# A change to a kernel

A Trainium2 kernel in raw Bass. Each change is traced through the code before it is run; then its result is given, and at the end why.

## The inputs

From the reference program:

~~~python
kernel_name = 'mk_prb_d1_jaxref_r4_5bc7a8'
_drawn_inputs = setup_inputs
def setup_inputs(seed: int=0):
    np.random.seed(seed)
    _w = jnp.asarray
    def _L0_attn_setup():
        import jax, jax.numpy as jnp
        import numpy as np
        D_MODEL = 256
        N_HEADS = 16
        D_HEAD = D_MODEL // N_HEADS
        WIN = 64
        NEG_INF = -1e+30
        def _band_mask(nb: int):
            ti = jnp.arange(WIN)[:, None]
            tj = jnp.arange(2 * WIN)[None, :]
            base = (tj >= ti + 1) & (tj <= ti + WIN)
            first = base & (tj >= WIN)
            rest = jnp.broadcast_to(base, (nb - 1, WIN, 2 * WIN))
            return jnp.concatenate([first[None], rest], axis=0)
        key = jax.random.key(seed)
        k1, k2, k3 = jax.random.split(key, 3)
        B, L = (4, 1024)
        x = jax.random.normal(k1, (B, L, D_MODEL), dtype=jnp.float32)
        w_qkv = jax.random.normal(k2, (D_MODEL, 3 * D_MODEL), dtype=jnp.float32) * (1.0 / np.sqrt(D_MODEL))
        w_out = jax.random.normal(k3, (D_MODEL, D_MODEL), dtype=jnp.float32) * (1.0 / np.sqrt(D_MODEL))
        return {'x': x, 'w_qkv': w_qkv, 'w_out': w_out}
    _L0_attn_in = _L0_attn_setup()
    def _L0_ffn_setup():
        import jax, jax.numpy as jnp
        import numpy as np
        E = 8
        K = 2
        CAP_FACTOR = 1.0
        key = jax.random.key(seed)
        k0, k1, k2, k3 = jax.random.split(key, 4)
        B, S, M, H = (4, 512, 256, 1024)
        x = jax.random.normal(k0, (B, S, M), jnp.float32)
        wg = jax.random.normal(k1, (M, E), jnp.float32) * 0.02
        w1 = jax.random.normal(k2, (E, M, H), jnp.float32) * 0.02
        b1 = jnp.zeros((E, H), jnp.float32)
        w2 = jax.random.normal(k3, (E, H, M), jnp.float32) * 0.02
        b2 = jnp.zeros((E, M), jnp.float32)
        return {'x': x, 'wg': wg, 'w1': w1, 'b1': b1, 'w2': w2, 'b2': b2}
    _L0_ffn_in = _L0_ffn_setup()
    _d = {'L0_attn_x': _L0_attn_in['x'], 'L0_attn_w_qkv': _L0_attn_in['w_qkv'], 'L0_attn_w_out': _L0_attn_in['w_out'], 'L0_ffn_wg': _L0_ffn_in['wg'], 'L0_ffn_w1': _L0_ffn_in['w1'], 'L0_ffn_b1': _L0_ffn_in['b1'], 'L0_ffn_w2': _L0_ffn_in['w2'], 'L0_ffn_b2': _L0_ffn_in['b2']}
    _x0 = _d['L0_attn_x']
    _d['L0_attn_x'] = jax.random.normal(jax.random.fold_in(jax.random.key(seed), 1), (4, 1024, 256), dtype=_x0.dtype)
    del _x0
    return _d
def setup_inputs(seed=0):
    import zlib
    import numpy as np
    out = dict(_drawn_inputs(seed))
    spreads = {'L0_ffn_b1': (0.0, 0.1), 'L0_ffn_b2': (0.0, 0.1)}
    factors = {}
    for name, (base, spread) in spreads.items():
        noise = np.random.default_rng([zlib.crc32(name.encode()), seed]).standard_normal(out[name].shape)
        drawn = base * np.exp(spread * noise) if base else spread * noise
        out[name] = jnp.asarray(drawn.astype(out[name].dtype))
    for name, factor in factors.items():
        out[name] = (out[name] * factor).astype(out[name].dtype)
    return out
~~~

## The kernel

This version passes the check below. Parts that the changes do not touch are left out, as marked.

~~~python
import concourse.bass as bass
from concourse import mybir
from contextlib import ExitStack
fp32 = mybir.dt.float32
fp32r = mybir.dt.float32r
bf16 = mybir.dt.bfloat16
u32 = mybir.dt.uint32
i32 = mybir.dt.int32
ALU = mybir.AluOpType
ACT = mybir.ActivationFunctionType
AX = mybir.AxisListType
P = 128
B, L, D = 4, 1024, 256
N = B * L
KD = D // P
NT = N // P
E, K, H = 8, 2, 1024
CAP = K * N // E
HC = H // P
ST = CAP // P
HALF = CAP // 2
NH, DH, WIN = 16, 16, 64
# ... lines 23 to 39 left out
def norm_phase(nc, m, x, xn_dram, wg, b1):
    G, C = 4, 4
    TURNS = NT // (G * C)
    ctx = ExitStack()
    with ctx:
        sb = lambda n, s, d: ctx.enter_context(nc.sbuf_tensor(n, s, d))
        sem = lambda n: ctx.enter_context(nc.semaphore(n))
        ps = lambda n: ctx.enter_context(nc.psum_tensor(n, [P, 512], fp32))
# ... lines 48 to 63 left out
        consts, made, chain = sem("n_consts"), sem("n_made"), sem("n_chain")
# ... lines 65 to 72 left out
        def normalise(eng, i, c, tiles):
            for j in tiles:
                eng.tensor_scalar(xnb[c][:, i * G + j, :], xin[c][:, i * G + j, :], mean[:, c, j:j + 1], rstd[:, c, j:j + 1],
                                  ALU.subtract, ALU.mult).then_inc(norm_done[c], 1)
# ... lines 77 to 89 left out
        def _(pool):
            pool.memset(m.eye[:, :], 0.0).then_inc(made, 1)
            pool.wait_ge(made, 1)
            pool.affine_select(out=m.eye[:, :], in_=m.eye[:, :], compare_op=ALU.not_equal, fill=1.0,
                               base=0, pattern=[[-1, P]], channel_multiplier=1).then_inc(consts, 1)
# ... lines 95 to 100 left out
            for sign in (1, -1):
                pool.wait_ge(made, n)
                for first in range(2):
                    for s in range(2):
                        part = m.mask[s * WIN:(s + 1) * WIN, first, :]
                        pool.affine_select(out=part, in_=part, compare_op=ALU.is_ge, fill=NEG,
                                           base=-1 if sign == 1 else WIN, pattern=[[sign, 2 * WIN]],
                                           channel_multiplier=-sign).then_inc(made, 1)
# ... lines 109 to 112 left out
        def _(dve):
            LINKS = 3 * C
            def link(ins, value):
                ins.then_inc(chain, 1)
                dve.wait_ge(chain, value)
            def statistics(i, c):
                dve.wait_ge(x_in[i * C + c], 16)
                for j in range(G):
                    ins = dve.bn_stats(stats[:, c, j, :], xin[c][:, i * G + j, :])
                n = i * LINKS + 3 * c
                link(ins, n + 1)
                even = lambda k: stats[:, c, :, k]
                dve.tensor_tensor(total[:, c, :], even(1), even(4), ALU.add)
                dve.tensor_tensor(gap[:, c, :], even(1), even(4), ALU.subtract)
                link(dve.tensor_tensor(spread[:, c, :], even(2), even(5), ALU.add), n + 2)
                dve.tensor_scalar(mean[:, c, :], total[:, c, :], 0.5, None, ALU.mult)
                link(dve.scalar_tensor_tensor(gap2[:, c, :], gap[:, c, :], 0.25, gap[:, c, :], ALU.mult, ALU.mult),
                     n + 3)
                dve.scalar_tensor_tensor(var[:, c, :], spread[:, c, :], 1.0 / D, gap2[:, c, :], ALU.mult, ALU.add)\
                    .then_inc(var_done, 1)
            def finish(i, c):
                dve.wait_ge(std_done, i * C + c + 1)
                dve.reciprocal(rstd[:, c, :], std[:, c, :]).then_inc(rstd_done, 1)
                dve.wait_ge(rstd_done, i * C + c + 1)
                normalise(dve, i, c, range(G - 1))
            dve.memset(eps[:, :], EPS).then_inc(consts, 1)
            dve.memset(psL[:, :], 0.0).then_inc(consts, 1)
# ... lines 140 to 144 left out
            dve.wait_ge(consts, 3)
            for s in range(2):
                dve.tensor_reduce(m.parity[:, s:s + 1],
                                  m.eye[:, :].rearrange("p (g s d) -> p s g d", s=2, d=DH)[:, s], AX.XY, ALU.add)
            dve.wait_ge(b1_t, 1)
            dve.tensor_copy(m.b1T[:, :], psB[:, 0:E * HC])
        @block.scalar
        def _(act):
            act.dma_start(wgs[:, :, :], wg.rearrange("(k p) e -> p k e", p=P)).then_inc(wg_in, 16)
            act.dma_start(raw_b1[:, :], b1.rearrange("e (c p) -> (e c) p", p=P)).then_inc(w_in, 16)
            act.sem_inc(xT_done, 4)
            act.sem_inc(lT_copied, 1)
            act.sem_inc(l_copied, 1)
            act.wait_ge(consts, 3)
            def roots(i, c):
                act.wait_ge(var_done, i * C + c + 1)
                act.activation(std[:, c, :], var[:, c, :], ACT.Sqrt, bias=eps[:, 0:1]).then_inc(std_done, 1)
            def logits_out(i):
                act.wait_ge(lT_done, i + 2)
                act.activation(lT[:, :], psL[:, :], ACT.Copy).then_inc(lT_copied, 1)
            def logits_in(i):
                act.wait_ge(l_done, i + 1)
                act.activation(m.logits[:, i * C * G:(i + 1) * C * G, :].rearrange("p (c j) e -> p j c e", c=C),
                               psX[:, :].rearrange("p (j c r) -> p j c r", j=G, c=C)[:, :, :, 0:E],
                               ACT.Copy).then_inc(l_copied, 1)
            roots(0, 0)
            for n in range(TURNS * C):
                i, c = n // C, n % C
                if n + 1 < TURNS * C:
                    roots((n + 1) // C, (n + 1) % C)
                if c == 0 and i:
                    logits_out(i - 1)
                for k in range(KD):
                    act.wait_ge(t_done, (i + 1) * TD + c * KD + k + 1)
                    act.activation(xT[:, c, k, :], psT[c % 2 * 2 + k][:, :], ACT.Copy).then_inc(xT_done, 1)
                if c == 1 and i:
                    logits_in(i - 1)
            logits_out(TURNS - 1)
            logits_in(TURNS - 1)
        @block.tensor
        def _(pe):
            pe.sem_inc(t_done, TD)
            pe.sem_inc(lT_done, 1)
            pe.wait_ge(consts, 3)
            pe.wait_ge(wg_in, 16)
            for i in range(TURNS):
                for c in range(C):
                    pe.wait_ge(norm_done[c], G * (i + 1))
                    pe.wait_ge(xT_done, i * TD + KD * (c + 1))
                    for k in range(KD):
                        for j in range(G):
                            last = pe.transpose(psT[c % 2 * 2 + k][:, j * P:(j + 1) * P],
                                                xnb[c][:, i * G + j, k * P:(k + 1) * P], m.eye[:, :])
                        last.then_inc(t_done, 1)
                pe.wait_ge(xT_done, 4 + (i + 1) * TD)
                pe.wait_ge(lT_copied, i + 1)
                for k in range(KD):
                    for c in range(C):
                        last = pe.matmul(psL[32 * c:32 * c + E, :], wgs[:, k, :], xT[:, c, k, :],
                                         start=(k == 0), stop=(k == KD - 1))
                last.then_inc(lT_done, 1)
                pe.wait_ge(lT_copied, i + 2)
                pe.wait_ge(l_copied, i + 1)
                for j in range(G):
                    last = pe.transpose(psX[:, j * P:(j + 1) * P], lT[:, j * P:(j + 1) * P], m.eye[:, :])
                last.then_inc(l_done, 1)
            pe.wait_ge(w_in, 16)
            pe.transpose(psB[:, 0:E * HC], raw_b1[:, :], m.eye[0:E * HC, 0:E * HC]).then_inc(b1_t, 1)
def route_phase(nc, m, xn_dram, w_qkv, w_out, w1, w2, b2):
    C = K * NT
    ctx = ExitStack()
    with ctx:
        sb = lambda n, s, d: ctx.enter_context(nc.sbuf_tensor(n, s, d))
        sem = lambda n: ctx.enter_context(nc.semaphore(n))
# ... lines 219 to 245 stand in the diff
        tabp = sb("r_tabp", [P, E * ST], fp32)
        pre_ps, tot_ps, tab_ps = ps("r_pre"), ps("r_tot"), ps("r_tab")
        UT, UL = L // 2 // P, L // 2
        xTh, xTl = sb("r_xTh", [P, KD, UL], fp32r), sb("r_xTl", [P, KD, UL], fp32r)
        psA = [ps(f"r_psA{i}") for i in range(2)]
        xnr_in, x_high, x_low = sem("r_xnr_in"), sem("r_x_high"), sem("r_x_low")
        item_done, item_free = sem("r_item_done"), sem("r_item_free")
        consts = sem("r_consts")
        chain = sem("r_chain")
        sh_done = sem("r_sh_done")
        ex_done = sem("r_ex_done")
# ... lines 257 to 267 stand in the diff
        @block.sync
        def _(sp):
            sp.dma_start(m.xnr[:, :, :], xn_dram.rearrange("(t p) d -> p t d", p=P)[:, 0:UT, :]).then_inc(xnr_in, 16)
            sp.dma_start(m.raw_qkv[:, :, :], w_qkv.rearrange("(k p) n -> p k n", p=P)).then_inc(w_in[0], 16)
            sp.dma_start(m.raw_out[:, :, :], w_out.rearrange("(k p) n -> p k n", p=P)).then_inc(w_in[1], 16)
            sp.dma_start(m.raw1[:, :, :], w1[0].rearrange("(k p) h -> p k h", p=P)).then_inc(w_in[2], 16)
            sp.dma_start(m.raw2[:, :, :], w2[0].rearrange("(c p) d -> p c d", p=P)).then_inc(late_in, 16)
            for e in range(E):
                sp.dma_start(m.b2b[:, e, :], b2[e:e + 1, :].broadcast_to([P, D])).then_inc(late_in, 16)
            sp.wait_ge(late_in, 16 * (1 + E))
            sp.wait_ge(item_free, 2 * 2 + UT)
            sp.dma_start(m.vs0[0:WIN, 1:UT, :], m.va0[WIN:P, 0:UT - 1, :]).then_inc(m.shift_in, 16)
            sp.dma_start(m.vs0[WIN:P, :, :], m.va0[0:WIN, :, :]).then_inc(m.shift_in, 16)
        @block.gpsimd
        def _(pool):
            pool.memset(m.k0[:, :, 0:WIN], 0.0)
# ... lines 284 to 312 stand in the diff
                act.wait_ge(w_in[i], 16)
                act.activation(high_part[:, :, :], raw[:, :, :], ACT.Copy).then_inc(high, 1)
                if i == 0:
                    for k in range(KD):
                        act.wait_ge(item_done, k + 1)
                        act.activation(xTh[:, k, :], psA[k][:, :], ACT.Copy).then_inc(x_high, 1)
            for n in range(4):
                act.wait_ge(item_done, KD + n + 1)
                if n % 2 == 0:
                    for s in range(2):
                        ins = act.activation(m.q0[:, n // 2, :, s, :],
                                             psA[n % 2][:, :].rearrange("p (n t) -> p n t", t=WIN),
                                             ACT.Copy, scale=m.parity[:, s:s + 1])
                else:
                    ins = act.activation(m.k0[:, n // 2, WIN:WIN + UL], psA[n % 2][:, :], ACT.Copy)
                ins.then_inc(item_free, 1)
            for g in range(C // R):
# ... lines 330 to 335 stand in the diff
                act.activation(m.va0[:, g, :], psA[g % 2][:, 0:D], ACT.Copy).then_inc(item_free, 1)
        @block.tensor
        def _(pe):
            pe.wait_ge(xnr_in, 16)
            for k in range(KD):
# ... lines 341 to 347 stand in the diff
            pe.matmul(tot_ps[:, :], ones[:, :], flat, start=True, stop=True).then_inc(sums_done, 1)
            pe.wait_ge(x_low, KD)
            pe.wait_ge(split, 1)
            for n in range(4):
                if n >= 2:
                    pe.wait_ge(item_free, n - 1)
                w = slice(n % 2 * D + n // 2 * P, n % 2 * D + (n // 2 + 1) * P)
                split_products(pe, psA[n % 2][:, :],
                               [(m.wqkv_h[:, k, w], m.wqkv_l[:, k, w], xTh[:, k, :], xTl[:, k, :])
                                for k in range(KD)]).then_inc(item_done, 1)
            pe.matmul(tab_ps[:, 0:2 * E * ST], zeros[:, :], zeros[:, :], start=True, stop=False)
            for g in range(C // R):
                pe.wait_ge(item_free, 4 + g - 1)
                tile, vc = slice(g * P, (g + 1) * P), slice(2 * D, 3 * D)
                split_products(pe, psA[g % 2][:, 0:D],
                               [(xTh[:, k, tile], xTl[:, k, tile], m.wqkv_h[:, k, vc], m.wqkv_l[:, k, vc])
                                for k in range(KD)]).then_inc(item_done, 1)
                for part in (hot_b, hot_tile, hot_place):
                    pe.wait_ge(part, g + 1)
                for r in range(R):
                    last = pe.matmul(tab_ps[:, 0:2 * E * ST], ohB[:, g % 2, r, :],
                                     ohV[:, g % 2, r, :, :].rearrange("p a c -> p (a c)"), start=False, stop=False)
                last.then_inc(hot_used, 1)
            pe.matmul(tab_ps[:, 0:2 * E * ST], zeros[:, :], zeros[:, :], start=False, stop=True).then_inc(tab_done, 1)
        @block.vector
        def _(dve):
            count = [0]
            def link(ins):
                count[0] += 1
                ins.then_inc(chain, 1)
# ... lines 378 to 442 stand in the diff
    YR, FR = len(m.y_out), 4
    ctx = ExitStack()
    with ctx:
        sb = lambda n, s, d: ctx.enter_context(nc.sbuf_tensor(n, s, d))
        sem = lambda n: ctx.enter_context(nc.semaphore(n))
        ps = lambda n: ctx.enter_context(nc.psum_tensor(n, [P, 512], fp32))
        raw1, raw2, w1h, w1l = m.raw1, m.raw2, m.w1h, m.w1l
        w2h, w2l = sb("m_w2h", [P, HC, D], fp32r), sb("m_w2l", [P, HC, D], fp32r)
        idx = sb("m_idx", [P, ST], u32)
        xg = [sb(f"m_xg{j}", [P, D], fp32) for j in range(ST)]
        xh, xl = sb("m_xh", [P, KD, CAP], fp32r), sb("m_xl", [P, KD, CAP], fp32r)
        hf = sb("m_hf", [P, FR, HALF], fp32)
        hh, hl = sb("m_hh", [P, 2, HC, HALF], fp32r), sb("m_hl", [P, 2, HC, HALF], fp32r)
        yb = m.yb
        psF = [ps(f"m_psF{i}") for i in range(4)]
        psY = [ps(f"m_psY{i}") for i in range(2)]
        psT = [ps(f"m_psT{i}") for i in range(2)]
        raw1_in, raw2_in, xnr_in = sem("m_raw1_in"), sem("m_raw2_in"), sem("m_xnr_in")
        w1h_done, w1l_done, w2h_done, w2l_done = (sem(f"m_{n}") for n in ("w1h_d", "w1l_d", "w2h_d", "w2l_d"))
        idx_done = sem("m_idx_done")
        xg_in = [sem(f"m_xg_in{j}") for j in range(ST)]
        t_done = sem("m_t_done")
        xh_done, xl_done = sem("m_xh_done"), sem("m_xl_done")
        f_done = sem("m_f_done")
        hh_done, hl_done = sem("m_hh_done"), sem("m_hl_done")
        y_done = sem("m_y_done")
        yb_done = sem("m_yb_done")
        y_out = m.y_out
        U = 2 * HC
        TG = 2 * KD
        EARLY = {3: 0, 5: 1}
        LATE = {3: 2, 5: 3}
        w1v = w1.rearrange("e (k p) h -> p (e k) h", p=P)
        w2v = w2.rearrange("e (c p) d -> p (e c) d", p=P)
        yv = y_dram.rearrange("(s p) d -> p s d", p=P)
        block = ctx.enter_context(nc.Block())
        def experts(eng, body):
            with eng.Fori(0, E - 1) as e:
                body(e, False)
            body(E - 1, True)
        @block.sync
        def _(sp):
            ut = L // 2 // P
            sp.dma_start(m.xnr[:, :, :], xn_dram.rearrange("(t p) d -> p t d", p=P)[:, ut:2 * ut, :])\
                .then_inc(xnr_in, 16)
            sp.sem_inc(raw1_in, 16)
            sp.sem_inc(raw2_in, 16)
            def body(e, last):
                if not last:
                    alone(sp, w1h_done, e + 1)
                    alone(sp, w1l_done, e + 1)
                    sp.dma_start(raw1[:, :, :], w1v[:, bass.ds((e + 1) * KD, KD), :]).then_inc(raw1_in, 16)
                    alone(sp, w2h_done, (e + 1) * HC)
                    alone(sp, w2l_done, (e + 1) * HC)
                    sp.dma_start(raw2[:, :, :], w2v[:, bass.ds((e + 1) * HC, HC), :]).then_inc(raw2_in, 16)
                for s in range(ST):
                    alone(sp, yb_done, e * ST + s + 3)
                    sp.dma_start(yv[:, bass.ds(e * ST + s, 1), :], yb[:, s % YR:s % YR + 1, :]).then_inc(y_out[s % YR], 16)
            experts(sp, body)
            sp.wait_ge(xnr_in, 16)
        @block.gpsimd
        def _(pool):
            def gathers(e, first):
                if not first:
                    alone(pool, t_done, e * TG)
                pool.tensor_copy(idx[:, :], m.token_of[:, bass.ds(e * ST, ST)]).then_inc(idx_done, 1)
                alone(pool, idx_done, e + 1)
                for j in range(ST):
# ... lines 511 to 513 left out
            def split_w2(e, first):
                if not first:
                    alone(pool, y_done, (e + 1) * ST)
                alone(pool, raw2_in, (e + 1) * 16)
                for c in range(HC):
# ... lines 519 to 522 left out
                    pool.tensor_tensor(w2l[:, c, :], raw2[:, c, :], w2h[:, c, :].bitcast(fp32), ALU.subtract)\
# ... lines 524 to 530 left out
        def _(act):
            def w1_high(e):
                act.wait_ge(raw1_in, (e + 1) * 16)
                act.activation(w1h[:, :, :], raw1[:, :, :], ACT.Copy).then_inc(w1h_done, 1)
            def x_high(e, groups):
                for g in groups:
                    act.wait_ge(t_done, e * TG + g + 1)
                    act.activation(xh[:, g % KD, (g // KD) * HALF:(g // KD + 1) * HALF], psT[g % 2][:, :], ACT.Copy)\
# ... lines 539 to 541 left out
            def body(e, last):
                for u in range(U):
# ... lines 544 to 547 left out
                    if u == 0:
                        alone(act, y_done, (e + 1) * ST)
# ... lines 550 to 558 left out
        def _(dve):
            def w1_low(e):
                dve.wait_ge(w1h_done, e + 1)
                dve.tensor_tensor(w1l[:, :, :], raw1[:, :, :], w1h[:, :, :].bitcast(fp32), ALU.subtract)\
                    .then_inc(w1l_done, 1)
            def x_low(e, groups):
                for g in groups:
                    k, half = g % KD, g // KD
                    dve.wait_ge(xh_done, e * TG + g + 1)
                    dve.tensor_tensor(xl[:, k, half * HALF:(half + 1) * HALF], psT[g % 2][:, :],
                                      xh[:, k, half * HALF:(half + 1) * HALF].bitcast(fp32), ALU.subtract)\
                        .then_inc(xl_done, 1)
            def y_row(e, s):
                dve.wait_ge(y_done, (e + 1) * ST + s + 1)
                dve.wait_ge(y_out[s % YR], 16 * (ST // YR * e + s // YR + 1))
                dve.tensor_tensor(yb[:, s % YR:s % YR + 1, :], psY[s % 2][:, 0:D].unsqueeze(1),
                                  m.b2b[:, bass.ds(e, 1), :], ALU.add).then_inc(yb_done, 1)
# ... lines 576 to 581 left out
            def body(e, last):
                for u in range(U):
                    dve.wait_ge(hh_done, e * U + u + 1)
                    dve.tensor_tensor(hl[:, u // HC, u % HC, :], hf[:, u % FR, :],
                                      hh[:, u // HC, u % HC, :].bitcast(fp32), ALU.subtract).then_inc(hl_done, 1)
                    if u in LATE:
                        x_low(e, (LATE[u],))
                for s in range(ST):
# ... lines 590 to 596 left out
        def _(pe):
            def transposes(e, groups):
                for g in groups:
                    k, half = g % KD, g // KD
                    pe.wait_ge(xl_done, e * TG + g + 1)
                    for j in range(ST // 2):
                        if k == 0:
                            pe.wait_ge(xg_in[half * ST // 2 + j], (e + 1) * 16)
                        last = pe.transpose(psT[g % 2][:, j * P:(j + 1) * P],
                                            xg[half * ST // 2 + j][:, k * P:(k + 1) * P], m.eye[:, :])
                    last.then_inc(t_done, 1)
            pe.sem_inc(xl_done, 2)
            pe.sem_inc(y_done, ST)
            transposes(0, range(KD))
            def body(e, last):
                pe.wait_ge(w1h_done, e + 1)
                pe.wait_ge(w1l_done, e + 1)
                for u in range(U):
# ... lines 615 to 618 left out
                    cols = slice(half * HALF, (half + 1) * HALF)
                    split_products(pe, psF[u % 4][:, :],
                                   [(w1h[:, k, c * P:(c + 1) * P], w1l[:, k, c * P:(c + 1) * P],
                                     xh[:, k, cols], xl[:, k, cols]) for k in range(KD)]).then_inc(f_done, 1)
# ... lines 623 to 626 left out
                for s in range(ST):
                    half, j = s // (ST // 2), s % (ST // 2)
                    if j == 0:
                        pe.wait_ge(hl_done, e * U + FR + HC * (half + 1))
                    pe.wait_ge(yb_done, e * ST + s + 1)
# ... lines 632 to 637 left out
def attention_phase(nc, m, x, xn_dram, y_dram, out):
    UT = L // 2 // P
    UL = UT * P
    UB = UL // WIN
    BLK = 4
# ... lines 643 to 657 left out
    for i, (kind, _) in enumerate(ITEMS):
# ... lines 659 to 664 left out
    PR, PTR, YG = 8, 8, 4
    GRP = 4
    ctx = ExitStack()
    with ctx:
        sb = lambda n, s, d: ctx.enter_context(nc.sbuf_tensor(n, s, d))
        sem = lambda n: ctx.enter_context(nc.semaphore(n))
        ps = lambda n: ctx.enter_context(nc.psum_tensor(n, [P, 512], fp32))
# ... lines 672 to 688 left out
        idx = [sb(f"a_idx{u}", [P, K, UT], u32) for u in range(2)]
# ... lines 690 to 703 left out
        o_even, o_free, o_high, o_low = (sem(f"a_o_{n}") for n in ("even", "free", "high", "low"))
# ... lines 705 to 739 left out
        def o_cols(parts, g):
            i = g // GRP % (STEPS // GRP)
            cols = slice((i % 2) * BLK * WIN, (i % 2 + 1) * BLK * WIN)
            return parts[g // STEPS % 2][:, i // 2, cols].rearrange("p (n t) -> p n t", n=BLK)
# ... lines 744 to 783 left out
        def _(pool):
            slots = m.slots[:, :].rearrange("p (k t) -> p k t", k=K)
            pool.tensor_copy(idx[0][:, :, :], slots[:, :, 0:UT]).then_inc(idx_done, 1)
            for r in range(len(m.y_out)):
                pool.wait_ge(m.y_out[r], 16 * (E * ST // len(m.y_out) + 1))
            def body(b, first, last):
                for t in range(BS):
                    u, s, r = t // STEPS, t % STEPS, t % PR
                    alone(pool, rsum_done, b * BS + t + 1)
                    for j in range(BLK):
                        e = pr[:, r, j, :]
                        pool.tensor_scalar(e, e, rsum[:, r, j:j + 1], 0.0, ALU.mult, ALU.add).then_inc(norm_done, 1)
                    if s == 0:
                        alone(pool, idx_done, b * 2 + u + 1)
                    if s % 2 == 0:
                        i = s // 2
                        if not (first and u == 0 and i < YG):
                            alone(pool, acc, (b * 2 + u) * K * UT + i - YG + 1)
                        pool.indirect_dma_start(yg[i % YG][:, :], None, y_dram,
                                                bass.IndirectOffsetOnAxis(ap=idx[u][:, i % K, i // K:i // K + 1],
                                                                          axis=0)).then_inc(yg_in[i % YG], 16)
                    if s == STEPS // 2 and not (last and u == 1):
                        pool.tensor_copy(idx[1 - u][:, :, :],
                                         slots[:, :, bass.ds(b * 2 * UT + (u + 1) * UT, UT)]).then_inc(idx_done, 1)
            batches(pool, body, lambda b: None)
        @block.scalar
        def _(act):
            def read_item(kind, j, u, n, bank):
# ... lines 812 to 814 left out
                if kind == "x":
                    act.activation(xTh[:, j, :], psA[bank][:, :], ACT.Copy).then_inc(x_high, 1)
                elif kind == "q":
                    for s in range(2):
                        ins = act.activation(qz[u][:, j, :, s, :], psA[bank][:, :].rearrange("p (n t) -> p n t", n=UB),
                                             ACT.Copy, scale=parity[:, s:s + 1])
                    ins.then_inc(item_free[bank], 1)
                else:
                    act.activation(va[u][:, j, :], psA[bank][:, 0:D], ACT.Copy).then_inc(item_free[bank], 1)
# ... lines 824 to 826 left out
            def steps(b, ts, first, last):
                for t in ts:
                    g = lagged(t, LAG_O, first)
                    if g is not None and g < BS and g % GRP == GRP - 1:
# ... lines 831 to 834 left out
                        act.activation(of[:, r, :, :], group_out()[:, :, 0, :], ACT.Copy, scale=parity[:, 0:1])\
                            .then_inc(o_even, 1)
                    g = lagged(t, LAG_O + 1, first)
                    if g is not None and g % GRP == GRP - 1:
                        act.wait_ge(o_free, b * (BS // GRP) + g // GRP + 1)
                        act.activation(o_cols(oTh, g), of[:, g // GRP % 2, :, :], ACT.Copy).then_inc(o_high, 1)
# ... lines 841 to 846 left out
                    if t < BS:
                        r = t % PR
                        for j in range(BLK):
                            act.wait_ge(max_done, (b * BS + t) * BLK + j + 1)
                            e = pr[:, r, j, :]
                            act.activation(e, e, ACT.Exp, scale=-1.0, bias=nmax[:, r, j:j + 1],
# ... lines 853 to 856 left out
        def _(dve):
            def read_item(kind, j, u, n, bank, xh_count):
                if kind == "x":
                    dve.wait_ge(x_high, xh_count)
                    dve.tensor_tensor(xTl[:, j, :], psA[bank][:, :], xTh[:, j, :].bitcast(fp32), ALU.subtract)\
# ... lines 862 to 866 left out
            def steps(b, ts, first, last):
                for t in ts:
                    if t < BS:
# ... lines 870 to 873 left out
                        for j in range(BLK):
                            band = 1 if t < STEPS and t // GRP % 2 == 0 and j == 0 else 0
                            dve.tensor_tensor_reduce(
                                out=pr[:, r, j, :], in0=psS[bank_of[t % 4]][:, j * P:(j + 1) * P],
                                in1=m.mask[:, band, :], scale=-(DH ** -0.5), scalar=BIG,
                                op0=ALU.add, op1=ALU.min, accum_out=nmax[:, r, j:j + 1]).then_inc(max_done, 1)
                    g = lagged(t, 1, first)
                    if g is not None and g < BS:
                        dve.wait_ge(exp_done, (b * BS + g + 1) * BLK)
                        dve.reciprocal(rsum[:, g % PR, :], sums[:, g % PR, :]).then_inc(rsum_done, 1)
# ... lines 884 to 890 left out
                    for i, u, kind, j in ended(lagged(t, LAG_I, first), first, last):
                        n = count(b, u, i, first, last)
                        if kind == "o":
                            add_out((1 - u) % 2, j, n, i % 2, (b * 2 + u) * K * UT)
# ... lines 895 to 897 left out
                    if g is not None and g < BS and g % 2 == 0:
                        u, i = g // STEPS % 2, g % STEPS // 2
                        ub = b * 2 + g // STEPS
                        tile, k = i // K, i % K
                        if i == 0:
                            dve.wait_ge(res_in[u], 16 * (b + (g // STEPS + 2) // 2))
                        dve.wait_ge(yg_in[i % YG], 16 * (ub * (K * UT // YG) + i // YG + 1))
                        if k == 1:
                            dve.wait_ge(acc, ub * K * UT + i)
                        dve.scalar_tensor_tensor(res[u][:, tile, :], yg[i % YG][:, :],
                                                 m.gates[:, bass.ds(ub * UT + k * NT + tile, 1)],
                                                 res[u][:, tile, :], ALU.mult, ALU.add).then_inc(acc, 1)
                    g = lagged(t, LAG_O, first)
                    if g is not None and g < BS and g % GRP == GRP - 1:
                        r = g // GRP % 2
                        dve.wait_ge(o_even, b * (BS // GRP) + g // GRP + 1)
                        dve.scalar_tensor_tensor(of[:, r, :, :], group_out()[:, :, 1, :], parity[:, 1:2],
                                                 of[:, r, :, :], ALU.mult, ALU.add).then_inc(o_free, 1)
                    g = lagged(t, LAG_O + 1, first)
                    if g is not None and g % GRP == GRP - 1:
                        dve.wait_ge(o_high, b * (BS // GRP) + g // GRP + 1)
                        dve.tensor_tensor(o_cols(oTl, g), of[:, g // GRP % 2, :, :], o_cols(oTh, g).bitcast(fp32),
                                          ALU.subtract).then_inc(o_low, 1)
            def add_out(u, j, n, bank, sums_before):
                dve.wait_ge(acc, sums_before)
                dve.wait_ge(item_done[bank], n + 1)
                dve.tensor_tensor(res[u][:, j, :], res[u][:, j, :], psA[bank][:, 0:D], ALU.add)\
                    .then_inc(item_free[bank], 1)
            def tail(b):
                steps(b, range(BS, BS + LAG_O + 1), False, True)
                for j in range(UT):
                    add_out(1, j, count(b, 1, NI - UT + j, False, True), j % 2, UNITS * K * UT)
            batches(dve, lambda b, first, last: steps(b, range(BS), first, last), tail)
        @block.tensor
        def _(pe):
            def product(kind, j, u, n, bank, xn_count, o_count, parts):
# ... lines 934 to 943 left out
                tile = slice(j * P, (j + 1) * P)
                for part in parts:
# ... lines 946 to 950 left out
                    w = {"q": slice(j * P, (j + 1) * P), "k": slice(D + j * P, D + (j + 1) * P),
                         "v": slice(2 * D, 3 * D), "o": slice(0, D)}[kind]
# ... lines 953 to 966 left out
            def scores(b, t, first):
# ... lines 968 to 975 left out
                for j in range(BLK):
                    blk = half * BLK + j
                    for i in range(2):
                        c = (s + i) % GRP
                        rows = slice(32 * c, 32 * c + 32)
                        ins = pe.matmul(psS[bank_of[(t + i) % 4]][:, j * P:(j + 1) * P],
                                        qz[u][rows, mt, blk, :, :].rearrange("p s t -> p (s t)"),
                                        kT[u][rows, mt, blk * WIN:blk * WIN + 2 * WIN], start=True, stop=True)
                        if j == BLK - 1:
                            ins.then_inc(s_done, 1)
            def steps(b, ts, first, last):
                for t in ts:
                    g = lagged(t, LAG_T, first)
                    if g is not None and g < BS:
# ... lines 990 to 992 left out
                        for j in range(BLK):
                            ins = pe.transpose(psP[g % 2][:, j * P:(j + 1) * P], pr[:, g % PR, j, :], m.eye[:, :])
                        ins.then_inc(t_done[g % 2], 1)
                    g = lagged(t, LAG_V, first)
                    if g is not None and g < BS and g % GRP == GRP - 1:
# ... lines 998 to 1005 left out
                        for j in range(BLK):
                            blk = half * BLK + j
                            v = (va if blk % 2 else vs)[g // STEPS % 2]
                            for c in range(GRP):
                                heads = slice(mt * P + 32 * c, mt * P + 32 * (c + 1))
                                ins = pe.matmul(psO[32 * c:32 * (c + 1), j * P:(j + 1) * P],
                                                v[:, blk // 2, heads], pT[:, (g - GRP + 1 + c) % PTR, j, :],
                                                start=True, stop=True)
                        ins.then_inc(pv_done, 1)
# ... lines 1015 to 1029 left out
def build(nc, x, w_qkv, w_out, wg, w1, b1, w2, b2, out):
    ctx = ExitStack()
    with ctx:
        sb = lambda n, s, d: ctx.enter_context(nc.sbuf_tensor(n, s, d))
        xn_dram = nc.dram_tensor("xn_scratch", (N, D), fp32, kind="Internal").ap()
        y_dram = nc.dram_tensor("y_scratch", (E * CAP, D), fp32, kind="Internal").ap()
# ... lines 1036 to 1039 left out
        m.logits = sb("logits", [P, NT, E], fp32)
        m.wqkv_h, m.wqkv_l = sb("wqkv_h", [P, KD, 3 * D], fp32r), sb("wqkv_l", [P, KD, 3 * D], fp32r)
        m.wout_h, m.wout_l = sb("wout_h", [P, KD, D], fp32r), sb("wout_l", [P, KD, D], fp32r)
        m.gates = sb("gates", [P, K * NT], fp32)
        m.slots = sb("slots", [P, K * NT], u32)
        m.token_of = sb("token_of", [P, E * ST], u32)
# ... lines 1046 to 1053 left out
        with ExitStack() as inner:
            m.b1T = inner.enter_context(nc.sbuf_tensor("b1T", [P, E * HC], fp32))
            m.b2b = inner.enter_context(nc.sbuf_tensor("b2b", [P, E, D], fp32))
            m.raw1 = inner.enter_context(nc.sbuf_tensor("raw1", [P, KD, H], fp32))
            m.raw2 = inner.enter_context(nc.sbuf_tensor("raw2", [P, HC, D], fp32))
            m.w1h = inner.enter_context(nc.sbuf_tensor("w1h", [P, KD, H], fp32r))
            m.w1l = inner.enter_context(nc.sbuf_tensor("w1l", [P, KD, H], fp32r))
# ... lines 1061 to 1069 left out
def kernel(**inputs):
# ... lines 1071 to 1076 left out
    for name in _INS:
        a = _np.ascontiguousarray(inputs[name])
        arrays[f"in_{name}"] = a
        args.append(nc.dram_tensor(f"in_{name}", a.shape, _mybir.dt.from_np(a.dtype), kind="ExternalInput").ap())
# ... lines 1081 to 1084 left out
~~~

## The check

Each version is built for the chip and then run in the instruction-level simulator with its race detector on. The run must end, and the outputs must be finite and agree with the reference within bounds. A version can fail by a data race, a semaphore race, a deadlock, NaN or inf, wrong values, a read of memory that it has not written, or a refusal by the build. The simulator fills memory that was never written with NaN and refuses most reads of bytes that still belong to an earlier tile.

## Change 1, to the kernel above

~~~diff
--- before.py
+++ after.py
@@ -219,27 +219,24 @@
         ps = lambda n: ctx.enter_context(nc.psum_tensor(n, [P, 512], fp32))
         t8 = lambda n: sb(n, [P, NT, E], fp32)
         tc = lambda n, d=fp32: sb(n, [P, C], d)
-        shifted, ex, score, tmp, tmp2 = t8("r_sh"), t8("r_ex"), t8("r_sc"), t8("r_t"), t8("r_t2")
-        red = sb("r_red", [P, NT], fp32)
+        shifted, ex, rest, tmp, tmp2 = t8("r_sh"), t8("r_ex"), t8("r_rest"), t8("r_t"), t8("r_t2")
+        warm = sb("r_warm", [P, 1], fp32)
+        top, second, den = (sb(f"r_{n}", [P, NT], fp32) for n in ("top", "second", "den"))
+        eid8 = sb("r_eid8", [P, K, NT], fp32)
         topv = sb("r_topv", [P, K, NT], fp32)
-        den = sb("r_den", [P, NT], fp32)
-        OH = sb("r_OH", [P, E, C], fp32)
         OHb = sb("r_OHb", [P, E, C], bf16)
         cum = sb("r_cum", [P, E, C], fp32)
         pos8 = sb("r_pos8", [P, E, C], fp32)
-        ones_c = tc("r_ones")
-        eid, pos, valid, kept, slotf, dslot = tc("r_eid"), tc("r_pos"), tc("r_valid"), tc("r_kept"), tc("r_slotf"), tc("r_ds")
-        dint, aint, bint = tc("r_di", i32), tc("r_ai", i32), tc("r_bi", i32)
-        af, bf = tc("r_af", bf16), tc("r_bf", bf16)
+        keep = sb("r_keep", [P, E, C], fp32)
+        pos, valid, kept, over, base = tc("r_pos"), tc("r_valid"), tc("r_kept"), tc("r_over"), tc("r_base")
+        dint, abint, abf = tc("r_di", i32), sb("r_abi", [P, 2, C], i32), sb("r_abf", [P, 2, C], fp32)
         tri = sb("r_tri", [P, P], bf16)
         ones = sb("r_onesb", [P, P], bf16)
         zeros = sb("r_zeros", [P, P], bf16)
-        iota_e = sb("r_iota_e", [P, E], fp32)
         iota_e8 = sb("r_iota_e8", [P, E], fp32)
         iota_p = sb("r_iota_p", [P, 1], fp32)
-        iota_t = sb("r_iota_t", [P, K, NT], bf16)
         iota_b = sb("r_iota_b", [P, P], bf16)
-        R = 16
+        R, PT = 16, 11
         ohB = sb("r_ohB", [P, 2, R, P], bf16)
         ohA = sb("r_ohA", [P, 2, R, E * ST], bf16)
         ohV = sb("r_ohV", [P, 2, R, 2, E * ST], bf16)
@@ -257,11 +254,13 @@
         oh_done = sem("r_oh_done")
         sums_done = sem("r_sums")
         hot_a, hot_b, hot_tile, hot_place = (sem(f"r_hot_{n}") for n in ("a", "b", "tile", "place"))
+        low0 = sem("r_low0")
         w_in, late_in = [sem(f"r_w_in{i}") for i in range(3)], sem("r_late_in")
         high, split = sem("r_high"), sem("r_split")
         hot_used = sem("r_hot_used")
         tab_done = sem("r_tab_done")
         block = ctx.enter_context(nc.Block())
+        CONSTS = 7
         assert C // R == UT
         wide = lambda t, g, n: t[:, g * R:(g + 1) * R].unsqueeze(2).broadcast_to([P, R, n])
         to_split = [(m.raw_qkv, m.wqkv_h, m.wqkv_l), (m.raw_out, m.wout_h, m.wout_l), (m.raw1, m.w1h, m.w1l)]
@@ -284,29 +283,36 @@
             pool.memset(m.vs0[0:WIN, 0, :], 0.0)
             pool.memset(zeros[:, :], 0.0).then_inc(consts, 1)
             pool.memset(ones[:, :], 1.0).then_inc(consts, 1)
-            pool.memset(ones_c[:, :], 1.0).then_inc(consts, 1)
+            pool.memset(keep[:, :, 1:C], 1.0)
+            pool.memset(keep[:, :, 0:1], 0.0).then_inc(consts, 1)
             pool.wait_ge(consts, 3)
-            pool.affine_select(out=tri[:, :], in_=ones[:, :], compare_op=ALU.is_gt, fill=0.0, base=0,
+            pool.affine_select(out=tri[:, :], in_=zeros[:, :], compare_op=ALU.is_gt, fill=-1.0, base=0,
                                pattern=[[1, P]], channel_multiplier=-1).then_inc(consts, 1)
             it = dict(allow_small_or_imprecise_dtypes=True)
-            pool.iota(iota_e[:, :], pattern=[[1, E]], base=0, channel_multiplier=0, **it).then_inc(consts, 1)
             pool.iota(iota_e8[:, :], pattern=[[1, E]], base=-E, channel_multiplier=0, **it).then_inc(consts, 1)
             pool.iota(iota_p[:, :], pattern=[[1, 1]], base=0, channel_multiplier=1, **it).then_inc(consts, 1)
-            pool.iota(iota_t[:, :, :], pattern=[[0, K], [1, NT]], base=0, channel_multiplier=0, **it).then_inc(consts, 1)
             pool.iota(iota_b[:, :], pattern=[[1, P]], base=0, channel_multiplier=0, **it).then_inc(consts, 1)
-            for i, (raw, high_part, low_part) in enumerate(to_split):
+            for i, (raw, high_part, low_part) in enumerate(to_split[0:2]):
                 pool.wait_ge(high, i + 1)
-                pool.tensor_tensor(low_part[:, :, :], raw[:, :, :], high_part[:, :, :].bitcast(fp32), ALU.subtract)\
-                    .then_inc(split, 1)
+                n = raw.shape[2] // 2
+                for k in range(KD):
+                    for h in range(2):
+                        cols = slice(h * n, (h + 1) * n)
+                        ins = pool.tensor_tensor(low_part[:, k, cols], raw[:, k, cols],
+                                                 high_part[:, k, cols].bitcast(fp32), ALU.subtract)
+                ins.then_inc(split, 1)
             for g in range(C // R):
                 pool.wait_ge(hot_a, g + 1)
                 if g >= 2:
                     pool.wait_ge(hot_used, g - 1)
-                pool.tensor_tensor(ohV[:, g % 2, :, 0, :], ohA[:, g % 2, :, :],
-                                   wide(iota_t[:, :, :].rearrange("p k t -> p (k t)"), g, E * ST), ALU.mult)\
-                    .then_inc(hot_tile, 1)
+                for r in range(PT):
+                    ins = pool.tensor_scalar(ohV[:, g % 2, r, 0, :], ohA[:, g % 2, r, :], float((g * R + r) % NT), 0.0,
+                                             ALU.mult, ALU.add)
+                ins.then_inc(hot_tile, 1)
         @block.scalar
         def _(act):
+            act.wait_ge(consts, 8)
+            act.activation(warm[:, :], iota_p[:, :], ACT.Exp, scale=0.0)
             act.wait_ge(sh_done, 1)
             act.activation(ex[:, :, :], shifted[:, :, :], ACT.Exp).then_inc(ex_done, 1)
             for i, (raw, high_part, _) in enumerate(to_split):
@@ -330,6 +336,8 @@
                 act.wait_ge(hot_a, g + 1)
                 if g >= 2:
                     act.wait_ge(hot_used, g - 1)
+                for r in range(PT, R):
+                    act.activation(ohV[:, g % 2, r, 0, :], ohA[:, g % 2, r, :], ACT.Copy, scale=float((g * R + r) % NT))
                 act.activation(ohV[:, g % 2, :, 1, :], ohA[:, g % 2, :, :], ACT.Copy, scale=iota_p[:, 0:1])\
                     .then_inc(hot_place, 1)
                 act.wait_ge(item_done, KD + 4 + g + 1)
@@ -341,7 +349,7 @@
                 for t in range(UT):
                     last = pe.transpose(psA[k][:, t * P:(t + 1) * P], m.xnr[:, t, k * P:(k + 1) * P], m.eye[:, :])
                 last.then_inc(item_done, 1)
-            pe.wait_ge(consts, 9)
+            pe.wait_ge(consts, CONSTS)
             pe.wait_ge(oh_done, 1)
             flat = OHb[:, :, :].rearrange("p e c -> p (e c)")
             pe.matmul(pre_ps[:, :], tri[:, :], flat, start=True, stop=True)
@@ -378,65 +386,64 @@
                 dve.wait_ge(chain, count[0])
             tokb = lambda t: t.unsqueeze(2).broadcast_to([P, NT, E])
             expb = lambda t: t.unsqueeze(1).broadcast_to([P, NT, E])
-            link(dve.tensor_reduce(red[:, :], m.logits[:, :, :], AX.X, ALU.max))
-            dve.tensor_tensor(shifted[:, :, :], m.logits[:, :, :], tokb(red[:, :]), ALU.subtract).then_inc(sh_done, 1)
+            ids = expb(iota_e8[:, :])
+            hot = lambda k: OHb[:, :, k * NT:(k + 1) * NT].rearrange("p e t -> p t e")
+            link(dve.tensor_reduce(top[:, :], m.logits[:, :, :], AX.X, ALU.max))
+            ins = dve.tensor_tensor(shifted[:, :, :], m.logits[:, :, :], tokb(top[:, :]), ALU.subtract)
+            ins.then_inc(sh_done, 1)
+            dve.wait_ge(sh_done, 1)
+            dve.wait_ge(consts, CONSTS)
+            link(dve.scalar_tensor_tensor(tmp[:, :, :], shifted[:, :, :], 0.0, ids, ALU.is_equal, ALU.mult))
+            link(dve.tensor_reduce(eid8[:, 0, :], tmp[:, :, :], AX.X, ALU.min))
+            link(dve.tensor_tensor(hot(0), ids, tokb(eid8[:, 0, :]), ALU.is_equal))
             dve.wait_ge(ex_done, 1)
-            link(dve.tensor_reduce(red[:, :], ex[:, :, :], AX.X, ALU.add))
-            link(dve.reciprocal(red[:, :], red[:, :]))
-            link(dve.tensor_tensor(score[:, :, :], ex[:, :, :], tokb(red[:, :]), ALU.mult))
-            dve.wait_ge(consts, 9)
-            for k in range(K):
-                link(dve.tensor_reduce(topv[:, k, :], score[:, :, :], AX.X, ALU.max))
-                link(dve.tensor_tensor(tmp[:, :, :], score[:, :, :], tokb(topv[:, k, :]), ALU.is_equal))
-                link(dve.tensor_tensor(tmp2[:, :, :], tmp[:, :, :], expb(iota_e8[:, :]), ALU.mult))
-                link(dve.tensor_reduce(red[:, :], tmp2[:, :, :], AX.X, ALU.min))
-                oh = OH[:, :, k * NT:(k + 1) * NT].rearrange("p e t -> p t e")
-                link(dve.tensor_tensor(oh, expb(iota_e8[:, :]), tokb(red[:, :]), ALU.is_equal))
-                if k == 0:
-                    link(dve.scalar_tensor_tensor(score[:, :, :], oh, -4.0, score[:, :, :], ALU.mult, ALU.add))
-            dve.tensor_copy(OHb[:, :, :], OH[:, :, :]).then_inc(oh_done, 1)
+            link(dve.scalar_tensor_tensor(rest[:, :, :], hot(0), -4.0, ex[:, :, :], ALU.mult, ALU.add))
+            link(dve.tensor_reduce(second[:, :], rest[:, :, :], AX.X, ALU.max))
+            link(dve.tensor_tensor(tmp[:, :, :], rest[:, :, :], tokb(second[:, :]), ALU.is_equal))
+            link(dve.tensor_tensor(tmp2[:, :, :], tmp[:, :, :], ids, ALU.mult))
+            link(dve.tensor_reduce(eid8[:, 1, :], tmp2[:, :, :], AX.X, ALU.min))
+            dve.tensor_tensor(hot(1), ids, tokb(eid8[:, 1, :]), ALU.is_equal).then_inc(oh_done, 1)
+            link(dve.tensor_scalar(den[:, :], second[:, :], 1.0, None, ALU.add))
+            link(dve.reciprocal(topv[:, 0, :], den[:, :]))
+            link(dve.tensor_tensor(topv[:, 1, :], second[:, :], topv[:, 0, :], ALU.mult))
             for k in range(KD):
                 dve.wait_ge(x_high, k + 1)
                 dve.tensor_tensor(xTl[:, k, :], psA[k][:, :], xTh[:, k, :].bitcast(fp32), ALU.subtract)\
                     .then_inc(x_low, 1)
-            link(dve.tensor_tensor(den[:, :], topv[:, 0, :], topv[:, 1, :], ALU.add))
-            link(dve.reciprocal(den[:, :], den[:, :]))
-            link(dve.tensor_tensor(topv[:, :, :], topv[:, :, :], den[:, :].unsqueeze(1).broadcast_to([P, K, NT]),
-                                   ALU.mult))
-            link(dve.tensor_tensor(pos8[:, :, :], OH[:, :, :],
-                                   iota_e[:, :].unsqueeze(2).broadcast_to([P, E, C]), ALU.mult))
-            link(dve.tensor_reduce(eid[:, :], pos8[:, :, :].rearrange("p e c -> p c e"), AX.X, ALU.add))
             dve.wait_ge(sums_done, 1)
-            tot = tot_ps[:, :].rearrange("p (e c) -> p e c", e=E)
-            for e in range(E):
-                ins = dve.tensor_tensor_scan(cum[:, e, :], ones_c[:, :], tot[:, e, :], 0.0, ALU.mult, ALU.add)
-            link(ins)
-            link(dve.tensor_tensor(pos8[:, :, :], cum[:, :, :], tot, ALU.subtract))
-            link(dve.tensor_tensor(cum[:, :, :], pos8[:, :, :],
-                                   pre_ps[:, :].rearrange("p (e c) -> p e c", e=E), ALU.add))
-            link(dve.tensor_tensor(pos8[:, :, :], cum[:, :, :], OH[:, :, :], ALU.mult))
-            link(dve.tensor_reduce(pos[:, :], pos8[:, :, :].rearrange("p e c -> p c e"), AX.X, ALU.add))
-            link(dve.tensor_scalar(valid[:, :], pos[:, :], float(CAP), None, ALU.is_lt))
-            link(dve.tensor_tensor(m.gates[:, :], topv[:, :, :].rearrange("p k t -> p (k t)"), valid[:, :], ALU.mult))
-            link(dve.tensor_tensor(kept[:, :], pos[:, :], valid[:, :], ALU.mult))
-            link(dve.scalar_tensor_tensor(slotf[:, :], eid[:, :], float(CAP), kept[:, :], ALU.mult, ALU.add))
-            link(dve.tensor_copy(m.slots[:, :], slotf[:, :]))
-            link(dve.tensor_scalar(valid[:, :], valid[:, :], -2.0 * E * CAP, 2.0 * E * CAP, ALU.mult, ALU.add))
-            link(dve.tensor_tensor(dslot[:, :], slotf[:, :], valid[:, :], ALU.add))
-            link(dve.tensor_copy(dint[:, :], dslot[:, :]))
-            link(dve.tensor_single_scalar(aint[:, :], dint[:, :], 7, ALU.arith_shift_right))
-            link(dve.tensor_single_scalar(bint[:, :], dint[:, :], P - 1, ALU.bitwise_and))
-            link(dve.tensor_copy(af[:, :], aint[:, :]))
-            link(dve.tensor_copy(bf[:, :], bint[:, :]))
+            flat = lambda t: t.rearrange("p e c -> p (e c)")
+            link(dve.tensor_tensor_scan(flat(cum[:, :, :]), flat(keep[:, :, :]), tot_ps[:, :], 0.0, ALU.mult, ALU.add))
+            link(dve.tensor_tensor(flat(pos8[:, :, :]), flat(cum[:, :, :]), pre_ps[:, :], ALU.add))
+            link(dve.tensor_tensor(cum[:, :, :], pos8[:, :, :], OHb[:, :, :], ALU.mult))
+            link(dve.tensor_reduce(pos[:, :], cum[:, :, :].rearrange("p e c -> p c e"), AX.X, ALU.add))
+            dve.tensor_scalar(over[:, :], pos[:, :], float(CAP), 2.0 * E * CAP, ALU.is_ge, ALU.mult)
+            link(dve.scalar_tensor_tensor(base[:, :], eid8[:, :, :].rearrange("p k t -> p (k t)"), float(CAP), pos[:, :],
+                                          ALU.mult, ALU.add))
+            link(dve.scalar_tensor_tensor(dint[:, :], base[:, :], float(E * CAP), over[:, :], ALU.add, ALU.add))
+            dve.tensor_single_scalar(abint[:, 0, :], dint[:, :], 7, ALU.arith_shift_right)
+            link(dve.tensor_single_scalar(abint[:, 1, :], dint[:, :], P - 1, ALU.bitwise_and))
+            link(dve.tensor_copy(abf[:, :, :], abint[:, :, :]))
             for g in range(C // R):
                 if g >= 2:
                     dve.wait_ge(hot_used, g - 1)
                 dve.tensor_tensor(ohA[:, g % 2, :, :], iota_b[:, 0:E * ST].unsqueeze(1).broadcast_to([P, R, E * ST]),
-                                  wide(af, g, E * ST), ALU.is_equal).then_inc(hot_a, 1)
-                dve.tensor_tensor(ohB[:, g % 2, :, :], iota_b[:, :].unsqueeze(1).broadcast_to([P, R, P]),
-                                  wide(bf, g, P), ALU.is_equal).then_inc(hot_b, 1)
+                                  wide(abf[:, 0, :], g, E * ST), ALU.is_equal).then_inc(hot_a, 1)
+                for r in range(R):
+                    ins = dve.tensor_scalar(ohB[:, g % 2, r, :], iota_b[:, :], abf[:, 1, g * R + r:g * R + r + 1], None,
+                                            ALU.is_equal)
+                ins.then_inc(hot_b, 1)
+            link(dve.tensor_scalar(valid[:, :], pos[:, :], float(CAP), None, ALU.is_lt))
+            dve.tensor_tensor(m.gates[:, :], topv[:, :, :].rearrange("p k t -> p (k t)"), valid[:, :], ALU.mult)
+            link(dve.tensor_tensor(kept[:, :], pos[:, :], valid[:, :], ALU.mult))
+            link(dve.scalar_tensor_tensor(base[:, :], eid8[:, :, :].rearrange("p k t -> p (k t)"), float(CAP), kept[:, :],
+                                          ALU.mult, ALU.add))
+            link(dve.tensor_scalar(m.slots[:, :], base[:, :], float(E * CAP), None, ALU.add))
+            dve.wait_ge(high, 3)
+            dve.tensor_tensor(m.w1l[:, :, :], m.raw1[:, :, :], m.w1h[:, :, :].bitcast(fp32), ALU.subtract)\
+                .then_inc(low0, 1)
             dve.wait_ge(tab_done, 1)
             link(dve.tensor_copy(tabp[:, :], tab_ps[:, E * ST:2 * E * ST]))
+            dve.wait_ge(low0, 1)
             link(dve.scalar_tensor_tensor(m.token_of[:, :], tab_ps[:, 0:E * ST], float(P), tabp[:, :],
                                           ALU.mult, ALU.add))
 def moe_phase(nc, m, xn_dram, w1, w2, y_dram):
~~~

### Trace

1. The hunks in order:
- Declarations: `red`, `score`, `OH`, `ones_c`, `eid`, `slotf`, `dslot`, `aint`, `bint`, `af`, `bf`, `iota_e`, `iota_t` go. `rest`, `warm`, `top`, `second`, `eid8`, `keep`, `over`, `base`, `abint`, `abf` come, with `PT = 11`.
- Semaphores: `low0` is added, and `CONSTS = 7`.
- gpsimd: `ones_c` becomes two memsets of `keep`; `tri` is now 0/-1; two iotas go; `to_split[0:2]` is split in pieces; `ohV[...,0,:]` is written by 11 `tensor_scalar`s per group.
- scalar, head: `act.wait_ge(consts, 8)` and a warm-up Exp into `warm`.
- scalar, loop: rows 11 to 15 of `ohV[...,0,:]` are written on ACT.
- tensor: the wait on `consts` changes from 9 to `CONSTS`.
- vector: top-2, positions, one-hots and slots are rewritten; the w1 low part moves here.

2. Space. N = 4096, NT = 32, C = 64, E = 8. Bytes removed per partition, `score` (1024) apart: `red` 128, `OH` 2048, `ones_c` 256, `eid`/`slotf`/`dslot` 768, `aint`/`bint` 512, `af`/`bf` 256, `iota_e` 32, `iota_t` 128: 4128 in all. Added, `rest` (1024, as large as `score`) apart: `top` and `second` 256, `eid8` 256, `keep` 2048, `over` and `base` 512, `abint` 512, `abf` 512, `warm` 4: 4100 before padding. The total is about level, so no growth worth a sum.

3. Semaphore `r_consts`, counted before. The increments are `zeros` 1, `ones` 2, `ones_c` 3, `tri` 4, `iota_e` 5, `iota_e8` 6, `iota_p` 7, `iota_t` 8, `iota_b` 9. The waits `consts, 9` on PE and DVE matched that.

4. The same semaphore after. `zeros` gives 1, `ones` 2, `pool.memset(keep[:, :, 0:1], 0.0).then_inc(consts, 1)` 3 (the memset of columns 1 to C carries none), `tri` 4, `iota_e8` 5, `iota_p` 6, `iota_b` 7. The pool's own `wait_ge(consts, 3)` is met by the first three. `CONSTS = 7` on PE and DVE equals the final count.

5. ACT's first instruction is now `act.wait_ge(consts, 8)`. Question: does an eighth increment exist? The candidates are all engines of `route_phase`. SP increments `xnr_in`, `w_in`, `late_in`, `m.shift_in`. ACT increments `ex_done`, `high`, `x_high`, `item_free`, `hot_place`. PE increments `item_done`, `sums_done`, `hot_used`, `tab_done`. DVE increments `chain`, `sh_done`, `oh_done`, `x_low`, `hot_a`, `hot_b`, `low0`. None names `consts`. Every line of `route_phase` is either printed or inside a hunk, and the pool's list ends at 7. The name is local, `consts = sem("r_consts")`; `norm_phase` has its own `n_consts`. So the value stops at 7 and the wait for 8 is never met, unless the semaphore began nonzero, which nothing printed suggests and the wait counts from zero elsewhere contradict.

6. What hangs behind it. ACT never reaches `act.wait_ge(sh_done, 1)` or the `Exp` that increments `ex_done`. DVE runs `top`, `shifted`, the link chain, `eid8[:, 0, :]`, `hot(0)`, then stops at `dve.wait_ge(ex_done, 1)`. PE runs the transposes into `psA`, passes `consts` at 7, and stops at `pe.wait_ge(oh_done, 1)`, which DVE increments only after `ex_done`. The pool stops at `pool.wait_ge(high, 1)`, an ACT increment. SP stops at `item_free` 2*2 + UT = 8, also ACT's. All five engines end blocked.

7. Does a race or refusal come sooner? DVE up to the stop: `top` is linked before `shifted` reads it; `shifted` is guarded by `sh_done` 1 before the `scalar_tensor_tensor`; `ids` reads `iota_e8`, whose increment is the fifth, and DVE waits 7, after which no other increment of `consts` remains; `tmp`, `eid8[:, 0, :]` and `hot(0)` are each linked. The count is met only with all seven increments, so it leaves no ambiguity. `tri` reads `zeros` after the wait on 3. These close.

8. The un-incremented `keep[:, :, 1:C]` memset: its reader is the scan, behind `sums_done`. Does the later increment of the neighbouring memset cover it? The Trainium skill's GPSIMD page says consecutive Pool instructions are not a barrier between cores, though each core takes its own partitions of each instruction in turn. The scan is never reached, so the question does not decide.

9. Legality at build. The Pool's `tensor_scalar` pieces read `ohA` and write `ohV`, both SBUF, so the rule that GpSimd has no PSUM access holds. The scan takes one PSUM tensor, `tot_ps`, with `keep` in SBUF; the `pos8` add likewise has one PSUM input, `pre_ps`; the PSUM page's limit of one PSUM tensor input for VectorE is kept. The pointer scalar `abf[:, 1, ...]` is fp32, [P, 1]. `warm` reads `iota_p` with shape [P, 1] on both sides. Nothing here is refused on the printed rules.

10. Values, briefly. `tri` holds -1 where column ≤ partition, so `pre_ps` is minus the count of partitions at or after the column's; added to the inclusive `cum` it gives the exclusive prefix, as the old form did. `keep` zero at column 0 restarts the flattened scan for each expert. `eid8` is e - E, and `float(E * CAP)` puts back the offset. In the one-hots, rows 0 to 10 on Pool and 11 to 15 on ACT cover R = 16, and PE waits for both `hot_tile` and `hot_place`. The DVE split of w1 waits `high, 3`, which ACT would give after `to_split`'s third entry. The values look right, but they are never computed.

11. Weighing. One fault is certain on every schedule: ACT waits for `consts` 8 while its seven increments end at 7, and every other engine then waits on ACT directly or through DVE. No earlier race or build refusal was found in the lines that run before it. The forecast is a hang in `route_phase`.

Verdict before the run: it deadlocks (chance of passing: 3 in 100).

### Result

The version deadlocked.

~~~text
DeadlockException: Deadlock detected!
simulate(): machine quiescent with 42 timeline(s) still parked — deadlock:
  core 0 I-524: parked on SemWait { wait: SyncWait { sync_type: semaphore, id: 138, ant_name: Some("r_item_free"), wait_mode: sem_ge_imm, wait_value: Some(8), wait_reg: None }, receive_overhead_ns: 0 }
  core 0 I-542: parked on SemWait { wait: SyncWait { sync_type: semaphore, id: 154, ant_name: Some("r_high"), wait_mode: sem_ge_imm, wait_value: Some(1), wait_reg: None }, receive_overhead_ns: 35 }
  core 0 I-604: parked on SemWait { wait: SyncWait { sync_type: semaphore, id: 139, ant_name: Some("r_consts"), wait_mode: sem_ge_imm, wait_value: Some(8), wait_reg: None }, receive_overhead_ns: 8 }
[cut]
~~~

## Trying a fix

Step 5 found it: `r_consts` parked on 8 (I-604) is `act.wait_ge(consts, 8)`, against seven increments. Step 6 explains `r_high` on 1 and `r_item_free` on 8; the message is cut after these. ACT needs the reachable count; the other printed waits, 3 and `CONSTS`, already match.

~~~diff
--- before.py
+++ after.py
@@ -312,5 +312,5 @@
         @block.scalar
         def _(act):
-            act.wait_ge(consts, 8)
+            act.wait_ge(consts, CONSTS)
             act.activation(warm[:, :], iota_p[:, :], ACT.Exp, scale=0.0)
             act.wait_ge(sh_done, 1)
~~~

The wait now asks for 7, which the pool reaches without needing ACT, and all seven increments include the one for `iota_p` that the warm-up Exp reads. ACT can then feed `ex_done`, `high` and `item_free`. No buffer or increment is added. The risk is a fault the hang hid: the scan, the one-hots shared by Pool and ACT, or the later w1 low part. Their printed waits and arithmetic agree, so a pass is likely. Chance of passing: 90 in 100.

The patched version passed the check.

The run confirms that a reachable count frees ACT, and that the rest of the change builds and runs to the end in the simulator with outputs within bounds; the patched version was not run on a chip. The patch cures the fault. The warm-up still waits for the pool's constants, including `iota_p`, and no part of the change is given up. No hunk was tested alone.

## Why change 1 failed

The deciding rule comes from the code: a `wait_ge` above the total of increments is never met. The version before the change was protected because ACT had no wait on this semaphore in `route_phase`, and the waits on PE and DVE equalled the full count. A chip would hang too (not run); the Trainium skill's page on debugging hangs lists an unsatisfiable set of semaphore waits as a usual cause.

The trace in hindsight. The forecast was right and by the right cause. Step 5, with the count of seven in step 4, decided it; step 6 named the waits of the pool and SP that the message prints.

One remark is false. Step 10 says of the values "they are never computed", yet `tri` and `keep` are written by the pool before it blocks, and step 6 itself has DVE run `eid8[:, 0, :]` and `hot(0)`.

The space sums, 4128 and 4100 bytes, recount the same.

The patched version keeps all other changed lines, so the points on `keep`, on operand legality and on values in steps 8 to 10 are settled for the build and the simulator only. Step 5's remark about a nonzero start was a guard, not a basis.

To carry over. When a change adds or drops increments of a shared semaphore, or adds a wait on it, recount the increments and compare every wait on it, on each engine, with the new total; a literal beside a named constant such as `CONSTS` deserves the first look.
